# Pool-engine ordering in the late weight preparation of an eight-batch attention and LoRA-expert sandwich kernel, with slot-scheduled threads

A Trainium2 kernel in raw Bass, reviewed for correctness before it was run.

## The reference

~~~python
import numpy as np
import jax
import jax.numpy as jnp
def _softmax(x, axis=-1):
    return jax.nn.softmax(x, axis=axis)
def _gelu(x):
    return jax.nn.gelu(x, approximate=True)
def _silu(x):
    return jax.nn.silu(x)
def _sigmoid(x):
    return jax.nn.sigmoid(x)
def _layernorm(x, axis=-1, eps=1e-05):
    m = jnp.mean(x, axis=axis, keepdims=True)
    v = jnp.var(x, axis=axis, keepdims=True)
    return (x - m) / jnp.sqrt(v + eps)
def _scatter_add(tgt, idx, src, axis=0):
    return tgt.at[idx].add(src)
def _segment_sum(src, seg, n):
    return jax.ops.segment_sum(src, seg, n)
kernel_name = 'mk_sandwich_d1_jaxref_r4_2e9ffb'
def setup_inputs(seed: int=0):
    np.random.seed(seed)
    _w = jnp.asarray
    def _L0_attn_setup():
        import math
        import jax, jax.numpy as jnp
        import numpy as np
        N_HEADS = 16
        D_EMBED = 256
        key = jax.random.key(seed)
        ks = jax.random.split(key, 5)
        b, l, d = (2, 512, D_EMBED)
        return {'x': jax.random.normal(ks[0], (b, l, d), dtype=jnp.float32), 'w_in': jax.random.normal(ks[1], (3 * d, d), dtype=jnp.float32) * 0.02, 'b_in': jax.random.normal(ks[2], (3 * d,), dtype=jnp.float32) * 0.02, 'w_out': jax.random.normal(ks[3], (d, d), dtype=jnp.float32) * 0.02, 'b_out': jax.random.normal(ks[4], (d,), dtype=jnp.float32) * 0.02}
    _L0_attn_in = _L0_attn_setup()
    def _L0_ffn_setup():
        import jax, jax.numpy as jnp
        import numpy as np
        B, S, D, F, E, R = (4, 512, 256, 1024, 8, 4)
        key = jax.random.key(seed)
        ks = jax.random.split(key, 8)
        s_in = 1.0 / np.sqrt(D)
        s_ff = 1.0 / np.sqrt(F)
        return {'hidden_states': jax.random.normal(ks[0], (B, S, D), jnp.float32), 'gate_W': jax.random.normal(ks[1], (E, D), jnp.float32) * s_in, 'gate_b': jnp.zeros((E,), jnp.float32), 'wi_W': jax.random.normal(ks[2], (F, D), jnp.float32) * s_in, 'wi_b': jnp.zeros((F,), jnp.float32), 'wo_W': jax.random.normal(ks[3], (D, F), jnp.float32) * s_ff, 'wo_b': jnp.zeros((D,), jnp.float32), 'lora_A': jax.random.normal(ks[4], (E, R, D), jnp.float32) * s_in, 'lora_B': jax.random.normal(ks[5], (E, F, R), jnp.float32) * 0.02}
    _L0_ffn_in = _L0_ffn_setup()
    _d = {'L0_attn_x': _L0_attn_in['x'], 'L0_attn_w_in': _L0_attn_in['w_in'], 'L0_attn_b_in': _L0_attn_in['b_in'], 'L0_attn_w_out': _L0_attn_in['w_out'], 'L0_attn_b_out': _L0_attn_in['b_out'], 'L0_ffn_gate_W': _L0_ffn_in['gate_W'], 'L0_ffn_gate_b': _L0_ffn_in['gate_b'], 'L0_ffn_wi_W': _L0_ffn_in['wi_W'], 'L0_ffn_wi_b': _L0_ffn_in['wi_b'], 'L0_ffn_wo_W': _L0_ffn_in['wo_W'], 'L0_ffn_wo_b': _L0_ffn_in['wo_b'], 'L0_ffn_lora_A': _L0_ffn_in['lora_A'], 'L0_ffn_lora_B': _L0_ffn_in['lora_B']}
    _x0 = _d['L0_attn_x']
    _d['L0_attn_x'] = jax.random.normal(jax.random.fold_in(jax.random.key(seed), 1), (8, 512, 256), dtype=_x0.dtype)
    del _x0
    return _d
def reference(L0_attn_x, L0_attn_w_in, L0_attn_b_in, L0_attn_w_out, L0_attn_b_out, L0_ffn_gate_W, L0_ffn_gate_b, L0_ffn_wi_W, L0_ffn_wi_b, L0_ffn_wo_W, L0_ffn_wo_b, L0_ffn_lora_A, L0_ffn_lora_B):
    def _L0_attn_ref(x, w_in, b_in, w_out, b_out):
        import math
        import jax, jax.numpy as jnp
        import numpy as np
        N_HEADS = 16
        D_EMBED = 256
        b, l, d = x.shape
        h = N_HEADS
        scale = 1.0 / math.sqrt(d // h)
        x_proj = (x @ w_in.T + b_in).reshape(b, l, h, -1)
        q, k, v = jnp.split(x_proj, 3, axis=-1)
        att = jnp.einsum('blhd,bmhd->blmh', q, k) * scale
        att = jax.nn.softmax(att, axis=2)
        opt = jnp.einsum('blmh,blhd->blhd', att, v).reshape(b, l, d)
        return opt @ w_out.T + b_out
    def _L0_ffn_ref(hidden_states, gate_W, gate_b, wi_W, wi_b, wo_W, wo_b, lora_A, lora_B):
        import jax, jax.numpy as jnp
        import numpy as np
        B, S, D, F, E, R = (4, 512, 256, 1024, 8, 4)
        x = hidden_states
        logits = jnp.einsum('bsd,ed->bse', x, gate_W) + gate_b
        top1 = jnp.argmax(jax.nn.softmax(logits, axis=-1), axis=-1)
        base = jnp.einsum('bsd,fd->bsf', x, wi_W) + wi_b
        out = jnp.zeros_like(x)
        for i in range(lora_A.shape[0]):
            lora = jnp.einsum('bsr,fr->bsf', jnp.einsum('bsd,rd->bsr', x, lora_A[i]), lora_B[i])
            inter = jax.nn.relu(base + lora)
            expert_out = jnp.einsum('bsf,df->bsd', inter, wo_W) + wo_b
            mask = (top1 == i).astype(x.dtype)[..., None]
            out = out + mask * expert_out
        return out
    x = L0_attn_x
    x = x + _layernorm(_L0_attn_ref(_layernorm(x, axis=-1), L0_attn_w_in, L0_attn_b_in, L0_attn_w_out, L0_attn_b_out), axis=-1)
    x = x + _layernorm(_L0_ffn_ref(_layernorm(x, axis=-1), L0_ffn_gate_W, L0_ffn_gate_b, L0_ffn_wi_W, L0_ffn_wi_b, L0_ffn_wo_W, L0_ffn_wo_b, L0_ffn_lora_A, L0_ffn_lora_B), axis=-1)
    return x
_drawn_inputs = setup_inputs
def setup_inputs(seed=0):
    import zlib
    import numpy as np
    out = dict(_drawn_inputs(seed))
    spreads = {'L0_ffn_gate_b': (0.0, 0.1), 'L0_ffn_wi_b': (0.0, 0.1), 'L0_ffn_wo_b': (0.0, 0.1)}
    factors = {}
    for name, (base, spread) in spreads.items():
        noise = np.random.default_rng([zlib.crc32(name.encode()), seed]).standard_normal(out[name].shape)
        drawn = base * np.exp(spread * noise) if base else spread * noise
        out[name] = jnp.asarray(drawn.astype(out[name].dtype))
    for name, factor in factors.items():
        out[name] = (out[name] * factor).astype(out[name].dtype)
    return out
~~~

## The kernel before

This version failed with a data race:

~~~text
RaceCondition: Serialization hazard (Pool instruction with Q7 core 0 reading SBUF partitions 32-47 then Pool instruction with Q7 core 2 reading SBUF partitions 32-47): the earlier instruction is Pool instruction #34 and engine Pool is only synchronized with Pool instructions through #32 when the current instruction issues; two Q7 cores both reading, or both writing, the same 16 SBUF partitions at the same time can corrupt data and hang the Pool engine (seen on trn2 hardware). Make the Pool engine wait for the earlier instruction's completion before it issues the current one.
Earlier instruction:
I-6681 :  PL TensorTensor out=[dt.float32r@lb_r_set+32768:[[1024, 32], [1, 1024]]] in=[dt.float32@y_set+32768:[[1024, 32], [1, 1024]], dt.float32@lb_r_set+32768:[[1024, 32], [1, 1024]]] op=AluOpType.subtract  update:S[s_split_p]++1
Current instruction:
I-6683 :  PL TensorScalarPtr wait:S[s_stat]>=16 out=[dt.float32@nmr_0_set:[[12, 128], [1, 4]]] in=[dt.float32@mv_0_set:[[8, 128], [2, 4]], -1] op0=AluOpType.mult reverse0=False op1=AluOpType.bypass reverse1=False apply_transpose=False is_tensor_scalar_addr=False is_scalar_tensor_tensor=False is_tensor_tensor_scan=False negate_second_output=False  update:S[s_norm]++1
~~~

~~~python
from contextlib import ExitStack
import numpy as np
import concourse.bass as bass
from concourse import mybir
F32 = mybir.dt.float32
F32R = mybir.dt.float32r
ALU = mybir.AluOpType
ACT = mybir.ActivationFunctionType
AX_X = mybir.AxisListType.X
B, L, D, H, F, E, R = 8, 512, 256, 16, 1024, 8, 4
NT = L // 128
EPS = 1e-5
PIECES = 5
XB = 4
GROUPS = 32
class Sem:
    def __init__(self, sem):
        self.sem, self.n = sem, 0
class Queue:
    def __init__(self):
        self.items, self.seen = [], {}
    def do(self, fn, sem=None, by=1):
        if sem is None:
            self.items.append(fn)
            return None
        sem.n += by
        self.items.append(lambda e: fn(e).then_inc(sem.sem, by))
        return (sem, sem.n)
    def wait(self, *points):
        for p in points:
            if p is None:
                continue
            sem, n = p
            if self.seen.get(sem, 0) >= n:
                continue
            self.seen[sem] = n
            self.items.append(lambda e, s=sem.sem, v=n: e.wait_ge(s, v))
    def play(self, e):
        for fn in self.items:
            fn(e)
def sandwich(nc, x, wqk, wv, bqk, wout, wgate, wi, lora, wib, wo, brows, ident, out):
    with ExitStack() as ctx:
        def sb(name, shape, dt=F32):
            return ctx.enter_context(nc.sbuf_tensor(name, shape, dt))
        def sem(name):
            return Sem(ctx.enter_context(nc.semaphore(name)))
        ps = [ctx.enter_context(nc.psum_tensor(f"ps{i}", [128, 2, 512], F32)) for i in range(3)]
        pu = [ctx.enter_context(nc.psum_tensor(f"pu{i}", [128, 512], F32)) for i in range(2)]
        xb = sb("xb", [128, XB, NT, D])
        xn = sb("xn", [128, NT, D])
        xnT = sb("xnT", [128, 2, 2, L], F32R)
        qk = sb("qk", [128, 4, 2, L], F32R)
        stack = sb("stack", [128, PIECES, 2, 2, L], F32R)
        vo = sb("vo", [128, 2, NT, D])
        oT = sb("oT", [128, 2, L])
        y = sb("y", [128, NT, D])
        yT = sb("yT", [128, 2, 2, L], F32R)
        inter = sb("inter", [128, 2, 8, L], F32R)
        wqk_r = sb("wqk_r", [128, 2, 2, 512], F32R)
        wv_r = sb("wv_r", [128, 2, 2, 256], F32R)
        wg_r = sb("wg_r", [128, 2, 2, 40], F32R)
        wi_r = sb("wi_r", [128, 2, 2, F], F32R)
        wo_r = sb("wo_r", [128, 2, 8, D], F32R)
        lb_r = sb("lb_r", [98, F], F32R)
        br_r = sb("br_r", [2, 808], F32R)
        wout_s = sb("wout_s", [128, 2, D])
        bqk_s = sb("bqk_s", [128, 4])
        wg_s = sb("wg_s", [128, 2, 40])
        id_s = sb("id_s", [128, 128])
        ones_r = sb("ones_r", [2, 128], F32R)
        ones = sb("ones", [2, 128])
        halves = sb("halves", [128, NT])
        w8 = sb("w8", [128, NT, E])
        nmax = sb("nmax", [128, 4, 2])
        ssum = sb("ssum", [128, 2, NT, H])
        srec = sb("srec", [128, NT, H])
        sone = sb("sone", [128, NT, H])
        st6 = [sb(f"st6_{i}", [128, NT, 6]) for i in range(2)]
        mv = [sb(f"mv_{i}", [128, NT, 2]) for i in range(2)]
        nmr = [sb(f"nmr_{i}", [128, 3, NT]) for i in range(2)]
        gs = sb("gs", [128, NT, 40])
        g8 = sb("g8", [128, 6, NT, E])
        g1 = sb("g1", [128, 5, NT])
        ml = sb("ml", [128, NT, E, R])
        mh = sb("mh", [128, NT, 32], F32R)
        ms = sb("ms", [128, NT, 98])
        lt_r = sb("lt_r", [98, L], F32R)
        s_w = [sem(f"s_w{i}") for i in range(12)]
        s_x = [sem(f"s_x{i}") for i in range(XB)]
        s_st = [sem(f"s_st{i}") for i in range(PIECES)]
        s_out = [sem(f"s_out{i}") for i in range(XB)]
        s_row = sem("s_row")
        s_const = sem("s_const")
        s_split_v = sem("s_split_v")
        s_split_p = sem("s_split_p")
        s_score = sem("s_score")
        s_max = sem("s_max")
        s_exp = sem("s_exp")
        s_unit = sem("s_unit")
        s_high = sem("s_high")
        s_low = sem("s_low")
        s_stat = sem("s_stat")
        s_norm = sem("s_norm")
        s_ratio = sem("s_ratio")
        s_gate = sem("s_gate")
        s_gexp = sem("s_gexp")
        PE, AC, DV, PO, SP = (Queue() for _ in range(5))
        def load(i, dst, src):
            return SP.do(lambda e: e.dma_start(dst, src), s_w[i], 16)
        free_x = [None] * XB
        x_here = {}
        def load_x(b):
            SP.wait(free_x[b % XB])
            x_here[b] = SP.do(lambda e: e.dma_start(
                xb[:, b % XB], x[b].rearrange("(t p) d -> p t d", p=128)), s_x[b % XB], 16)
        load_x(0)
        wqk_st = oT[:].rearrange("p a b -> p (a b)").rearrange("p (c m) -> p c m", c=2)
        wv_st = y[:, 0:2, :]
        c_wqk = load(0, wqk_st, wqk)
        c_id = load(1, id_s[:], ident)
        c_bqk = load(2, bqk_s[:], bqk)
        c_wv = load(3, wv_st, wv)
        rows_st = xn[0:1, 0:4, :].rearrange("p a b -> p (a b)")[:, 0:808]
        c_rows = load(4, rows_st, brows)
        load_x(1)
        wi_st = vo[:, 1, :, :].rearrange("p a b -> p (a b)")
        wo_st = xb[:, 2:4].rearrange("p x t d -> p (x t d)").rearrange("p (f d) -> p f d", f=8)
        c_wo = load(5, wo_st, wo)
        c_wi0 = load(6, wi_st, wi[:, 0, :])
        c_wg = load(8, wg_s[:], wgate)
        c_wout = load(9, wout_s[:], wout)
        PO.do(lambda e: e.memset(ones[:], 1.0), s_const)
        PO.do(lambda e: e.memset(halves[:], -0.5), s_const)
        for i in range(E):
            PO.do(lambda e, i=i: e.memset(w8[:, :, i:i + 1], float(E - i)), s_const)
        c_const = PO.do(lambda e: e.memset(ms[:, :, 96:98], 1.0), s_const)
        DV.wait(c_const)
        c_ones = DV.do(lambda e: e.tensor_copy(ones_r[:], ones[:]), s_split_v)
        DV.wait(c_wqk)
        for (lo, hi, k) in ((0, 256, 0.25), (256, 512, 1.0)):
            a = DV.do(lambda e, lo=lo, hi=hi, k=k: e.tensor_scalar(
                wqk_r[:, 0, :, lo:hi], wqk_st[:, :, lo:hi], k, None, ALU.mult), s_split_v)
            DV.wait(a)
            c_sqk = DV.do(lambda e, lo=lo, hi=hi, k=k: e.scalar_tensor_tensor(
                wqk_r[:, 1, :, lo:hi], wqk_st[:, :, lo:hi], k, wqk_r[:, 0, :, lo:hi].bitcast(F32),
                ALU.mult, ALU.subtract), s_split_v)
        DV.wait(c_bqk)
        c_bq = DV.do(lambda e: e.tensor_scalar(bqk_s[:, 0:2], bqk_s[:, 0:2], 0.25, None, ALU.mult), s_split_v)
        def split(q, sem_, high, low, whole):
            a = q.do(lambda e: e.tensor_copy(high, whole), sem_)
            q.wait(a)
            return q.do(lambda e: e.tensor_tensor(low, whole, high.bitcast(F32), ALU.subtract), sem_)
        DV.wait(c_wv)
        c_sv = split(DV, s_split_v, wv_r[:, 0], wv_r[:, 1], wv_st)
        DV.wait(c_rows)
        a = DV.do(lambda e: e.tensor_copy(br_r[0:1, :], rows_st), s_split_v)
        DV.wait(a)
        rl = ctx.enter_context(nc.sbuf_tensor("rl", [1, 1024], F32R))
        a = DV.do(lambda e: e.tensor_tensor(rl[:, 0:808], rows_st, br_r[0:1, :].bitcast(F32), ALU.subtract), s_split_v)
        SP.wait(a)
        c_brow = SP.do(lambda e: e.dma_start(br_r[1:2, :].bitcast(F32), rl[:, 0:808].bitcast(F32)), s_row, 16)
        BV, BO, BW, BG = (slice(0, 256), slice(256, 512), slice(512, 768), slice(768, 808))
        late = {}
        def split_late():
            PO.wait(c_wo)
            p = split(PO, s_split_p, wo_r[:, 0], wo_r[:, 1], wo_st)
            free_x[2] = free_x[3] = p
            late["wo"] = p
            PO.wait(c_wi0)
            p0 = split(PO, s_split_p, wi_r[:, 0, 0], wi_r[:, 1, 0], wi_st)
            yield
            SP.wait(p0)
            c = load(7, wi_st, wi[:, 1, :])
            PO.wait(c)
            p = split(PO, s_split_p, wi_r[:, 0, 1], wi_r[:, 1, 1], wi_st)
            SP.wait(p)
            free_v[1].append(p)
            late["wi"] = p
            PO.wait(c_wg)
            late["wg"] = split(PO, s_split_p, wg_r[:, 0], wg_r[:, 1], wg_s[:])
            lst = y[0:98].rearrange("p a b -> p (a b)")
            SP.wait(c_sv)
            c = load(10, lst[0:96], lora)
            c = load(10, lst[96:98], wib)
            PO.wait(c)
            a = PO.do(lambda e: e.tensor_copy(lb_r[:, :], lst), s_split_p)
            PO.wait(a)
            PO.do(lambda e: e.tensor_tensor(rl[:, :], lst[96:97], lb_r[96:97].bitcast(F32), ALU.subtract), s_split_p)
            a = PO.do(lambda e: e.tensor_tensor(lb_r[32:64], lst[32:64], lb_r[32:64].bitcast(F32), ALU.subtract),
                      s_split_p)
            SP.wait(a, c_brow)
            late["lb"] = SP.do(lambda e: e.dma_start(lb_r[97:98].bitcast(F32), rl[:, :].bitcast(F32)), s_row, 16)
            late["y"] = a
            yield
        unit_n = [0]
        unit_free = [[], []]
        evacs = []
        def unit(pe, evac):
            i = unit_n[0] % 2
            unit_n[0] += 1
            PE.wait(*unit_free[i])
            done = pe(pu[i])
            def later():
                unit_free[i] = evac(pu[i], done)
            evacs.append(later)
        def mm(out_, lhsT, rhs, start, stop, sem_=None):
            return PE.do(lambda e: e.matmul(out_, lhsT, rhs, start=start, stop=stop), sem_)
        def three(out_, lT, r, chunks, first=True, last=False, sem_=None):
            n = len(chunks)
            for i, c in enumerate(chunks):
                for j, (a, b_) in enumerate(((0, 0), (0, 1), (1, 0))):
                    end = last and i == n - 1 and j == 2
                    p = mm(out_, lT(a, c), r(b_, c), first and i == 0 and j == 0, end, sem_ if end else None)
            return p
        def transposes(src, c, ready):
            def pe(bank):
                PE.wait(c_id, *ready)
                for t in range(NT):
                    p = PE.do(lambda e, t=t: e.transpose(bank[:, t * 128:(t + 1) * 128],
                                                         src[:, t, c * 128:(c + 1) * 128], id_s[:]),
                              s_unit if t == NT - 1 else None)
                return p
            return pe
        def high_low(high, low, wait_free, got, bias=None, relu=False):
            def evac(bank, done):
                AC.wait(done, *wait_free)
                if relu:
                    h = AC.do(lambda e: e.activation(high, bank[:], ACT.Relu), s_high)
                elif bias is not None:
                    AC.wait(c_bq)
                    h = AC.do(lambda e: e.activation(high, bank[:], ACT.Identity, bias=bias), s_high)
                else:
                    h = AC.do(lambda e: e.activation(high, bank[:], ACT.Copy), s_high)
                DV.wait(h)
                hf = high.bitcast(F32)
                if relu:
                    p = DV.do(lambda e: e.scalar_tensor_tensor(low, bank[:], 0.0, hf, ALU.max, ALU.subtract), s_low)
                elif bias is not None:
                    p = DV.do(lambda e: e.scalar_tensor_tensor(low, bank[:], bias, hf, ALU.add, ALU.subtract), s_low)
                else:
                    p = DV.do(lambda e: e.tensor_tensor(low, bank[:], hf, ALU.subtract), s_low)
                got.append(p)
                return [p]
            return evac
        def stats(i, src, t, ready):
            DV.wait(*ready)
            a = DV.do(lambda e: e.bn_stats(st6[i][:, t, :], src[:, t, :]), s_stat)
            DV.wait(a)
            return DV.do(lambda e: e.bn_aggr(mv[i][:, t, :], st6[i][:, t, :]), s_stat)
        def rstd(i, ready):
            PO.wait(ready, c_const)
            PO.do(lambda e: e.tensor_scalar(nmr[i][:, 0, :], mv[i][:, :, 0], -1.0, None, ALU.mult), s_norm)
            a = PO.do(lambda e: e.tensor_scalar(nmr[i][:, 1, :], mv[i][:, :, 1], EPS, None, ALU.add), s_norm)
            PO.wait(a)
            a = PO.do(lambda e: e.tensor_tensor(nmr[i][:, 2, :], nmr[i][:, 1, :], halves[:], ALU.pow), s_norm)
            PO.wait(a)
            return a
        def norm(i, dst, src, t):
            return PO.do(lambda e: e.tensor_scalar(dst[:, t, :], src[:, t, :], nmr[i][:, 0, t:t + 1],
                                                   nmr[i][:, 2, t:t + 1], ALU.add, ALU.mult), s_norm)
        free_v = [[], []]
        v_here = {}
        piece_here = {}
        piece_free = [None] * PIECES
        xnT_free, xn_free, qk_free = [], [], []
        pre_done = set()
        def pre(b):
            xs = xb[:, b % XB]
            for t in range(NT):
                a = stats(0, xs, t, [x_here[b]] + last_rstd[0])
                if t % 2:
                    yield "go"
            last_rstd[0] = [rstd(0, a)]
            PO.wait(*xn_free)
            n = [norm(0, xn, xs, t) for t in range(NT)][-1]
            yield "go"
            if b:
                yield "go"
            hl = []
            free = list(xnT_free)
            for c in range(2):
                yield "unit"
                unit(transposes(xn, c, [n]), high_low(xnT[:, 0, c], xnT[:, 1, c], free, hl))
            yield "go"
            xn_free[:] = [unit_done(0)]
            got = []
            fr = list(qk_free)
            for m in range(4):
                yield "unit"
                part, c = m // 2, m % 2
                def pe(bank, m=m):
                    PE.wait(*hl, c_sqk)
                    return three(bank[:], lambda a, k: wqk_r[:, a, k, m * 128:(m + 1) * 128],
                                 lambda a, k: xnT[:, a, k, :], (0, 1), last=True, sem_=s_unit)
                unit(pe, high_low(qk[:, 2 * part, c], qk[:, 2 * part + 1, c], fr, got, bias=bqk_s[:, m:m + 1]))
            yield "go"
            last = []
            for j in range(4):
                ring = (4 * b + j) % PIECES
                SP.wait(got[-1], piece_free[ring])
                for p in range(2):
                    s = 2 * j + p
                    for t in range(4):
                        qa, ka = t // 2, 2 + t % 2
                        dst = stack[64 * p + t:64 * p + 64:4, ring].rearrange("p q c l -> p q (c l)")
                        src = qk[s:128:8, qa:ka + 1:ka - qa].rearrange("p q c l -> p q (c l)")
                        z = SP.do(lambda e, dst=dst, src=src: e.dma_start(dst.bitcast(F32), src.bitcast(F32)),
                                  s_st[ring], 16)
                piece_here[4 * b + j] = z
                last.append(z)
                if j == 1 and b:
                    piece_wait.append((4 * b + j, None))
                if j < 3 and b:
                    need = 4 * b + j + 1 - PIECES
                    while need >= 0 and need not in piece_used:
                        yield "go"
                if j < 3 and b:
                    piece_free[(4 * b + j + 1) % PIECES] = piece_used.get(4 * b + j + 1 - PIECES)
            qk_free[:] = last
            for u in range(2):
                yield "unit"
                def pe(bank, u=u):
                    PE.wait(c_sv, c_brow, c_ones)
                    for k in range(2):
                        t = 2 * u + k
                        o = bank[:, k * 256:(k + 1) * 256]
                        three(o, lambda a, c: xnT[:, a, c, t * 128:(t + 1) * 128], lambda a, c: wv_r[:, a, c, :],
                              (0, 1))
                        p = mm(o, ones_r[:], br_r[:, BV], False, True, s_unit)
                    return p
                def evac(bank, done, u=u):
                    AC.wait(done, *free_v[b % 2])
                    p = AC.do(lambda e: e.activation(vo[:, b % 2, 2 * u:2 * u + 2, :].rearrange("p a b -> p (a b)"),
                                                     bank[:], ACT.Copy), s_high)
                    v_here[b] = p
                    return [p]
                unit(pe, evac)
            xnT_free[:] = [unit_done(0)]
            yield "go"
            pre_done.add(b)
        def unit_done(_):
            return (s_unit, s_unit.n)
        last_rstd = [[], []]
        piece_used = {}
        piece_wait = []
        exp_done = {}
        oT_free, y_free, yT_free, inter_free, lt_free = [], [], [], [], []
        def ln_into(b, xs, done):
            for t in range(NT):
                a = stats(1, y, t, [done] + last_rstd[1])
                if t % 2:
                    yield "go"
            rstd(1, a)
            for t in range(NT):
                n = norm(1, y, y, t)
            PO.wait(n)
            for t in range(NT):
                last = PO.do(lambda e, t=t: e.tensor_tensor(xs[:, t, :], xs[:, t, :], y[:, t, :], ALU.add), s_norm)
            last_rstd[1] = [last]
            yield "go"
            yield "go"
        def post(b):
            xs = xb[:, b % XB]
            v = vo[:, b % 2]
            DV.wait(exp_done[b], *last_ratio)
            a = DV.do(lambda e: e.reciprocal(srec[:], ssum[:, b % 2]), s_ratio)
            DV.wait(a)
            a = DV.do(lambda e: e.tensor_tensor(sone[:], ssum[:, b % 2], srec[:], ALU.mult), s_ratio)
            ssum_free[b % 2] = a
            PO.wait(a, v_here[b])
            for t in range(NT):
                vt = v[:, t, :].rearrange("p (h d) -> p h d", h=H)
                o = PO.do(lambda e, vt=vt, t=t: e.tensor_tensor(
                    vt, vt, sone[:, t, :].unsqueeze(2).to_broadcast([128, H, 16]), ALU.mult), s_norm)
            last_ratio[:] = [o]
            yield "go"
            yield "go"
            got = []
            fr = list(oT_free)
            for c in range(2):
                yield "unit"
                def evac(bank, done, c=c):
                    AC.wait(done, *fr)
                    p = AC.do(lambda e: e.activation(oT[:, c, :], bank[:], ACT.Copy), s_high)
                    got.append(p)
                    return [p]
                unit(transposes(v, c, [o]), evac)
            free_v[b % 2] = [unit_done(0)]
            yield "go"
            ys = []
            fr2 = list(y_free)
            for u in range(2):
                yield "unit"
                def pe(bank, u=u):
                    PE.wait(*got, c_wout, c_brow, c_ones)
                    for k in range(2):
                        t = 2 * u + k
                        o_ = bank[:, k * 256:(k + 1) * 256]
                        for c in range(2):
                            mm(o_, oT[:, c, t * 128:(t + 1) * 128], wout_s[:, c, :], c == 0, False)
                        p = mm(o_, ones_r[:], br_r[:, BO], False, True, s_unit)
                    return p
                def evac(bank, done, u=u):
                    AC.wait(done, late["y"], *fr2)
                    p = AC.do(lambda e: e.activation(y[:, 2 * u:2 * u + 2, :].rearrange("p a b -> p (a b)"),
                                                     bank[:], ACT.Copy), s_high)
                    ys.append(p)
                    return [p]
                unit(pe, evac)
            oT_free[:] = [unit_done(0)]
            yield "go"
            yield from ln_into(b, xs, ys[-1])
            for t in range(NT):
                a = stats(1, xs, t, last_rstd[1])
                if t % 2:
                    yield "go"
            rstd(1, a)
            n = [norm(1, y, xs, t) for t in range(NT)][-1]
            last_rstd[1] = [n]
            yield "go"
            yield "go"
            hl = []
            fr = list(yT_free)
            for c in range(2):
                yield "unit"
                unit(transposes(y, c, [n]), high_low(yT[:, 0, c], yT[:, 1, c], fr, hl))
            y_read = unit_done(0)
            yield "go"
            gd = []
            yield "unit"
            def pe(bank):
                PE.wait(*hl, late["wg"])
                for t in range(NT):
                    o_ = bank[:, t * 40:(t + 1) * 40]
                    three(o_, lambda a_, c: yT[:, a_, c, t * 128:(t + 1) * 128], lambda a_, c: wg_r[:, a_, c, :],
                          (0, 1))
                    p = mm(o_, ones_r[:], br_r[:, BG], False, True, s_unit)
                return p
            def evac(bank, done):
                DV.wait(done, *gate_free)
                p = DV.do(lambda e: e.tensor_copy(gs[:].rearrange("p t g -> p (t g)"), bank[:, 0:160]), s_gate)
                gd.append(p)
                return [p]
            unit(pe, evac)
            yield "go"
            def dv(fn):
                p = DV.do(fn, s_gate)
                DV.wait(p)
                return p
            def wide(i):
                return g1[:, i, :].unsqueeze(2).to_broadcast([128, NT, E])
            lg = gs[:, :, 0:8]
            DV.wait(gd[0])
            dv(lambda e: e.tensor_reduce(g1[:, 0, :], lg, AX_X, ALU.max))
            a = dv(lambda e: e.tensor_tensor(g8[:, 0], lg, wide(0), ALU.subtract))
            AC.wait(a)
            ge = AC.do(lambda e: e.activation(g8[:, 1], g8[:, 0], ACT.Exp), s_gexp)
            yield "go"
            DV.wait(ge)
            dv(lambda e: e.tensor_reduce(g1[:, 1, :], g8[:, 1], AX_X, ALU.add))
            dv(lambda e: e.reciprocal(g1[:, 2, :], g1[:, 1, :]))
            dv(lambda e: e.tensor_tensor(g8[:, 2], g8[:, 1], wide(2), ALU.mult))
            dv(lambda e: e.tensor_reduce(g1[:, 3, :], g8[:, 2], AX_X, ALU.max))
            dv(lambda e: e.tensor_tensor(g8[:, 3], g8[:, 2], wide(3), ALU.is_equal))
            dv(lambda e: e.tensor_tensor(g8[:, 4], g8[:, 3], w8[:], ALU.mult))
            dv(lambda e: e.tensor_reduce(g1[:, 4, :], g8[:, 4], AX_X, ALU.max))
            dv(lambda e: e.tensor_tensor(g8[:, 5], g8[:, 4], wide(4), ALU.is_equal))
            DV.wait(*ml_free)
            dv(lambda e: e.tensor_tensor(ml[:], gs[:, :, 8:40].rearrange("p t (e r) -> p t e r", e=E),
                                         g8[:, 5].unsqueeze(3).to_broadcast([128, NT, E, R]), ALU.mult))
            mlf = ml[:].rearrange("p t e r -> p t (e r)")
            dv(lambda e: e.tensor_copy(mh[:], mlf))
            for k in range(2):
                dv(lambda e, k=k: e.tensor_copy(ms[:, :, 32 * k:32 * k + 32], mh[:].bitcast(F32)))
            a = dv(lambda e: e.tensor_tensor(ms[:, :, 64:96], mlf, mh[:].bitcast(F32), ALU.subtract))
            gate_free[:] = [a]
            yield "go"
            yield "unit"
            lt = []
            def pe(bank):
                PE.wait(a)
                for t in range(NT):
                    p = PE.do(lambda e, t=t: e.transpose(bank[0:98, t * 128:(t + 1) * 128], ms[:, t, :], id_s[:]),
                              s_unit if t == NT - 1 else None)
                ml_free[:] = [p]
                return p
            def evac(bank, done):
                AC.wait(done, *lt_free)
                p = AC.do(lambda e: e.activation(lt_r[:], bank[0:98, :], ACT.Copy), s_high)
                lt.append(p)
                return [p]
            unit(pe, evac)
            yield "go"
            got = []
            fr = list(inter_free)
            for f in range(8):
                yield "unit"
                def pe(bank, f=f):
                    PE.wait(*lt, late["wi"], late["lb"])
                    three(bank[:], lambda a_, c: wi_r[:, a_, c, f * 128:(f + 1) * 128],
                          lambda a_, c: yT[:, a_, c, :], (0, 1))
                    return mm(bank[:], lb_r[:, f * 128:(f + 1) * 128], lt_r[:], False, True, s_unit)
                unit(pe, high_low(inter[:, 0, f, :], inter[:, 1, f, :], fr, got, relu=True))
            yT_free[:] = lt_free[:] = [unit_done(0)]
            yield "go"
            ys = []
            for u in range(2):
                yield "unit"
                def pe(bank, u=u):
                    PE.wait(got[-1], late["wo"])
                    for k in range(2):
                        t = 2 * u + k
                        o_ = bank[:, k * 256:(k + 1) * 256]
                        three(o_, lambda a_, f: inter[:, a_, f, t * 128:(t + 1) * 128],
                              lambda a_, f: wo_r[:, a_, f, :], range(8))
                        p = mm(o_, ones_r[:], br_r[:, BW], False, True, s_unit)
                    return p
                def evac(bank, done, u=u):
                    AC.wait(done, y_read)
                    p = AC.do(lambda e: e.activation(y[:, 2 * u:2 * u + 2, :].rearrange("p a b -> p (a b)"),
                                                     bank[:], ACT.Copy), s_high)
                    ys.append(p)
                    return [p]
                unit(pe, evac)
                if u == 0:
                    yield "go"
            inter_free[:] = [unit_done(0)]
            yield "go"
            yield from ln_into(b, xs, ys[-1])
            y_free[:] = list(last_rstd[1])
            SP.wait(last_rstd[1][0])
            free_x[b % XB] = SP.do(lambda e: e.dma_start(out[b].rearrange("(t p) d -> p t d", p=128), xs),
                                   s_out[b % XB], 16)
            stores.append(free_x[b % XB])
        last_ratio, gate_free, ml_free, stores = [], [], [], []
        ssum_free = [None, None]
        score_done, max_done, group_exp = {}, {}, {}
        def where(g):
            b, k = divmod(g, GROUPS)
            return b, k // 8, k % 8 // 2, k % 2
        def scores(g):
            b, j, t, c = where(g)
            piece = 4 * b + j
            PE.wait(piece_here[piece])
            if g >= 3:
                PE.wait(group_exp[g - 3])
            bank = ps[g % 3]
            ring = piece % PIECES
            for p in range(2):
                q = slice(64 * p, 64 * p + 64)
                z = PE.do(lambda e, p=p, q=q: e.matmul(bank[:, p, :], stack[q, ring, 0, c, t * 128:(t + 1) * 128],
                                                       stack[q, ring, 1, c, :], start=True, stop=True),
                          s_score if p else None)
            score_done[g] = z
            if k_last(g):
                piece_used[piece] = z
                if piece + PIECES < 4 * (b + 1) or True:
                    piece_free[ring] = z
        def k_last(g):
            return g % 8 == 7
        def maxima(g):
            DV.wait(score_done[g])
            if g >= 4:
                DV.wait(group_exp[g - 4])
            max_done[g] = DV.do(lambda e: e.tensor_reduce(nmax[:, g % 4, :], ps[g % 3][:], AX_X, ALU.max,
                                                          negate=True), s_max)
        def exps(g):
            b, j, t, c = where(g)
            AC.wait(max_done[g], ssum_free[b % 2] if g % GROUPS == 0 else None)
            for p in range(2):
                h = 8 * c + 2 * j + p
                z = AC.do(lambda e, p=p, h=h: e.activation(ps[g % 3][:, p, :], ps[g % 3][:, p, :], ACT.Exp,
                                                           bias=nmax[:, g % 4, p:p + 1],
                                                           accum_out=ssum[:, b % 2, t, h:h + 1]), s_exp)
            group_exp[g] = z
            exp_done[b] = z
        threads = []
        def slot(g):
            attn = g is not None
            total = B * GROUPS
            if attn and g + 2 < total:
                scores(g + 2)
            if attn and g + 1 < total:
                maxima(g + 1)
            now, evacs[:] = evacs[:], []
            for fn in now:
                fn()
            if attn:
                exps(g)
            granted = False
            for th in list(threads):
                if th["want"] == "unit":
                    if granted:
                        continue
                    granted = True
                try:
                    th["want"] = next(th["gen"])
                except StopIteration:
                    threads.remove(th)
        def start(gen):
            threads.append({"gen": gen, "want": "go"})
        def late_thread():
            for _ in split_late():
                yield "go"
        start(pre(0))
        while 0 not in pre_done:
            slot(None)
        load_x_next = 2
        scores(0)
        scores(1)
        maxima(0)
        start(late_thread())
        for g in range(B * GROUPS):
            b, k = divmod(g, GROUPS)
            if k == 0:
                if b:
                    start(post(b - 1))
                if b + 1 < B:
                    start(pre(b + 1))
            if k == 8 and load_x_next < B and load_x_next <= b + 2:
                load_x(load_x_next)
                load_x_next += 1
            if k == GROUPS - 3 and b + 1 < B:
                while (b + 1) not in pre_done or any(4 * (b + 1) + j not in piece_here for j in range(4)):
                    side_only()if False else None
                    break
            slot(g)
        start(post(B - 1))
        while threads or evacs:
            slot(None)
        SP.wait(*stores)
        block = ctx.enter_context(nc.Block())
        @block.sync
        def _(e):
            SP.play(e)
        @block.tensor
        def _(e):
            PE.play(e)
        @block.scalar
        def _(e):
            AC.play(e)
        @block.vector
        def _(e):
            DV.play(e)
        @block.gpsimd
        def _(e):
            PO.play(e)
def kernel(L0_attn_x, L0_attn_w_in, L0_attn_b_in, L0_attn_w_out, L0_attn_b_out, L0_ffn_gate_W, L0_ffn_gate_b,
           L0_ffn_wi_W, L0_ffn_wi_b, L0_ffn_wo_W, L0_ffn_wo_b, L0_ffn_lora_A, L0_ffn_lora_B):
    import concourse.bacc as bacc
    from concourse.bass_utils import run_bass_kernel_spmd
    def arr(a):
        return np.asarray(a)
    def chunks(wT):
        k, n = wT.shape
        return np.ascontiguousarray(wT.reshape(k // 128, 128, n).transpose(1, 0, 2))
    w_in = arr(L0_attn_w_in).reshape(H, 3, 16, D)
    b_in = arr(L0_attn_b_in).reshape(H, 3, 16)
    w5 = w_in.reshape(2, 8, 3, 16, D).transpose(2, 0, 3, 1, 4)
    b5 = b_in.reshape(2, 8, 3, 16).transpose(2, 0, 3, 1)
    wqk = chunks(w5[0:2].reshape(512, D).T)
    bqk = np.ascontiguousarray(b5[0:2].reshape(4, 128).T)
    wv = chunks(w_in[:, 2].reshape(256, D).T)
    bv = b_in[:, 2].reshape(256)
    wout = chunks(arr(L0_attn_w_out).T)
    lora_a = arr(L0_ffn_lora_A).reshape(E * R, D)
    wgate = chunks(np.concatenate([arr(L0_ffn_gate_W), lora_a]).T)
    wi = chunks(arr(L0_ffn_wi_W).T)
    wo = chunks(arr(L0_ffn_wo_W).T)
    lora_b = np.transpose(arr(L0_ffn_lora_B), (0, 2, 1)).reshape(E * R, F)
    lora = np.concatenate([lora_b, lora_b, lora_b])
    wib = np.stack([arr(L0_ffn_wi_b)] * 2)
    brows = np.concatenate([bv, arr(L0_attn_b_out), arr(L0_ffn_wo_b), arr(L0_ffn_gate_b),
                            np.zeros(E * R, np.float32)])[None, :]
    ins = {"x": arr(L0_attn_x), "wqk": wqk, "wv": wv, "bqk": bqk, "wout": wout, "wgate": wgate, "wi": wi,
           "lora": lora, "wib": wib, "wo": wo, "brows": brows, "ident": np.eye(128, dtype=np.float32)}
    nc = bacc.Bacc("TRN2", target_bir_lowering=False, num_devices=1)
    arrays, aps = {}, []
    for name, a in ins.items():
        a = np.ascontiguousarray(a)
        arrays["in_" + name] = a
        aps.append(nc.dram_tensor("in_" + name, a.shape, mybir.dt.from_np(a.dtype), kind="ExternalInput").ap())
    aps.append(nc.dram_tensor("out_y", (B, L, D), F32, kind="ExternalOutput").ap())
    sandwich(nc, *aps)
    r = run_bass_kernel_spmd(nc, [arrays], core_ids=[0])
    return r.results[0]["out_y"]
~~~

## The change

The kernel runs attention, layer norms and a top-1 LoRA-expert feed-forward over eight batches. Raw engine queues are filled by one generator-based scheduler, so that one batch's projections and another's feed-forward fill the gaps between score groups. This version makes the Pool engine wait for its two partition-offset subtractions in the late weight preparation, the `rl` row and `lb_r[32:64]`. Later full-height Pool instructions then cannot meet them on another Q7 core.

~~~diff
--- before.py
+++ after.py
@@ -184,11 +184,13 @@
             c = load(10, lst[96:98], wib)
             PO.wait(c)
             a = PO.do(lambda e: e.tensor_copy(lb_r[:, :], lst), s_split_p)
             PO.wait(a)
-            PO.do(lambda e: e.tensor_tensor(rl[:, :], lst[96:97], lb_r[96:97].bitcast(F32), ALU.subtract), s_split_p)
+            a = PO.do(lambda e: e.tensor_tensor(rl[:, :], lst[96:97], lb_r[96:97].bitcast(F32), ALU.subtract), s_split_p)
+            PO.wait(a)
             a = PO.do(lambda e: e.tensor_tensor(lb_r[32:64], lst[32:64], lb_r[32:64].bitcast(F32), ALU.subtract),
                       s_split_p)
+            PO.wait(a)
             SP.wait(a, c_brow)
             late["lb"] = SP.do(lambda e: e.dma_start(lb_r[97:98].bitcast(F32), rl[:, :].bitcast(F32)), s_row, 16)
             late["y"] = a
             yield
~~~

## The check

The check is the build for the chip, then a run in the instruction-level simulator with its race detector on. The run must end, and the outputs must be finite and agree with the reference within bounds. The ways it can end:

A. it passes
B. a data race: two accesses to the same memory (SBUF, PSUM or DRAM) that nothing orders, a PSUM bank conflict among them
C. a semaphore race: a wait that different increments can meet, or an increment or clear that is not ordered with a wait and can change what the wait sees
D. deadlock or hang: instructions wait on each other for ever, whether the build finds the cycle, the simulator stops, or the run times out
E. NaN or inf turns up in an output or on the way
F. wrong values: finite, but they differ from the reference by more than the check allows
G. a read of memory that was never written or still holds another tile's data, or an access out of bounds
H. the build refuses the kernel: no space, an operand or instruction that the hardware rules do not allow, or a check of the builder such as low-precision accumulation
I. the chip stops the program with an error

## The review, before the run

**The edit.** The reported pair was the `lb_r[32:64]` subtraction against `rstd(0)` of `pre(1)`. Both offset subtractions now take a point on `s_split_p`, and Pool waits on each before it issues anything else. The Trainium skill's GPSIMD Engine Reference says program order does not hold the Q7 cores against each other, so a completion wait is the right remedy. No other Pool instruction starts above partition 0. This hazard is closed.

**Deadlock.** Every wait names a point created earlier in generation order, and each queue is filled in that order. That order is itself a legal execution, so no cycle exists.

**Scores.** `scores(g)` waits `group_exp[g - 3]`, `maxima(g)` waits the scores and `group_exp[g - 4]`, and `exps(g)` waits `max_done[g]`. The three `ps` pairs and four `nmax` slots are safe.

**Units.** One unit is granted per slot and its evacuation runs in the next slot. `unit_free` is therefore set before buffer `i` returns. ACT reads the bank before DVE through `DV.wait(h)`.

**Stack ring.** Each piece waits for the last score of the piece five earlier, and the `need` loop ensures that point exists for all but the first piece of a batch, where the start slot of `pre` does. Safe.

**Semaphores.** DMA waits use full totals, and the two loads on `s_w[10]` are waited at 32. Safe.

**Layouts and numerics.** Head order, the high/low stacking, the 98 rows of `lb_r` and the PSUM start flags agree. `sone` is about 1, as the reference's einsum implies.

**Length of `post`.** This place deserves the least trust. `post` yields 18 units and 24 gos, so its final store is generated on its 43rd step. `post(0)` starts at g=32 and has priority over `pre(2)`, so `free_x[0]` is set at g=74. `GROUPS` is only 32, so `post(1)` starts at g=64 while `post(0)` is still running.

**`xb`.** `if k == 8 and load_x_next < B and load_x_next <= b + 2` calls `load_x(4)` before slot 72. There `SP.wait(free_x[b % XB])` sees `free_x[0]`, which is still None, so nothing is waited for.
- SP's previous wait is in `pre(2)`, for the score that frees piece 6, generated at slot 53. SP can therefore start the load of `x[4]` into `xb[:, 0]` from about that time.
- `post(0)` generates its final `xs[:, t, :] + y[:, t, :]` on Pool at slot 72 and stores `xs` at 74.
- Pool never waits on that load's `s_x[0]`, and the load never waits on Pool. A DMA write and a Pool read and write of the same bytes are unordered. The values would be wrong as well.

**`y`.** `post(1)` loses units to `post(0)` at slots 67 and 69, and copies `fr2 = list(y_free)` at slot 71.
- `y_free` is filled only at slot 74, so `fr2` is empty.
- At slot 73, `AC.wait(done, late["y"], *fr2)` lets ACT write `y[:, 0:2]`.
- Pool's in-place norm and add of `post(0)` on `y` were generated at slot 72. PE's `done` descends from Pool only through the `sone` multiply at slot 64. ACT's latest `max_done` was generated at slot 71. Neither covers slot 72, so this is a second unordered pair.

**Earlier faults.** Nothing from g=2 to 71 looks unordered. `vo` is guarded by `free_v`, `oT` by `oT_free`, the second write of `y` in one `post` by `y_read`, and `ms` by `ml_free`. The build accepted the previous version, and the edit adds only waits.

Chances: A 4%, B 88%, C 2%, D 1%, E 1%, F 2%, G 1%, H 0.5%, I 0.5%.

Forecast: B

## The result

The version failed with a data race.

~~~text
RaceCondition: Single-core race (core 0)
WRITE(y) without proper synchronization with prior op WRITE(y) which is Pool instruction #85, but this WRITE is only synchronized with Pool instructions through #81.
Prior Instruction I-6760 :  PL TensorScalarPtr wait:S[s_norm]>=57 out=[dt.float32@y_set:[[1024, 128], [1, 256]]] in=[dt.float32@y_set:[[1024, 128], [1, 256]], dt.float32@nmr_1_set:[[12, 128], [1, 1]], dt.float32@nmr_1_set+8:[[12, 128], [1, 1]]] op0=AluOpType.add reverse0=False op1=AluOpType.mult reverse1=False apply_transpose=False is_tensor_scalar_addr=False is_scalar_tensor_tensor=False is_tensor_tensor_scan=False negate_second_output=False  update:S[s_norm]++1
Current Instruction I-3968 : ACT Activation wait:S[s_unit]>=60 out=[dt.float32@y_set:[[1024, 128], [1, 512]]] in=[dt.float32@pu1_set:[[512, 128], [1, 512]], 0, 1, 0] func=ActivationFunctionType.Copy  update:S[s_high]++1
~~~

## The repair

A later version passed the same check. Against the failing version:

~~~diff
--- before.py
+++ after.py
@@ -54,6 +54,7 @@
         vo = sb("vo", [128, 2, NT, D])
         oT = sb("oT", [128, 2, L])
         y = sb("y", [128, NT, D])
+        y2 = sb("y2", [128, NT, D])
         yT = sb("yT", [128, 2, 2, L], F32R)
         inter = sb("inter", [128, 2, 8, L], F32R)
         wqk_r = sb("wqk_r", [128, 2, 2, 512], F32R)
@@ -75,9 +76,9 @@
         ssum = sb("ssum", [128, 2, NT, H])
         srec = sb("srec", [128, NT, H])
         sone = sb("sone", [128, NT, H])
-        st6 = [sb(f"st6_{i}", [128, NT, 6]) for i in range(2)]
-        mv = [sb(f"mv_{i}", [128, NT, 2]) for i in range(2)]
-        nmr = [sb(f"nmr_{i}", [128, 3, NT]) for i in range(2)]
+        st6 = [sb(f"st6_{i}", [128, NT, 6]) for i in range(3)]
+        mv = [sb(f"mv_{i}", [128, NT, 2]) for i in range(3)]
+        nmr = [sb(f"nmr_{i}", [128, 3, NT]) for i in range(3)]
         gs = sb("gs", [128, NT, 40])
         g8 = sb("g8", [128, 6, NT, E])
         g1 = sb("g1", [128, 5, NT])
@@ -155,7 +156,7 @@
         DV.wait(c_rows)
         a = DV.do(lambda e: e.tensor_copy(br_r[0:1, :], rows_st), s_split_v)
         DV.wait(a)
-        rl = ctx.enter_context(nc.sbuf_tensor("rl", [1, 1024], F32R))
+        rl = inter[0:1, 0, 0:2, :].rearrange("p a b -> p (a b)")
         a = DV.do(lambda e: e.tensor_tensor(rl[:, 0:808], rows_st, br_r[0:1, :].bitcast(F32), ALU.subtract), s_split_v)
         SP.wait(a)
         c_brow = SP.do(lambda e: e.dma_start(br_r[1:2, :].bitcast(F32), rl[:, 0:808].bitcast(F32)), s_row, 16)
@@ -268,6 +269,8 @@
         pre_done = set()
         def pre(b):
             xs = xb[:, b % XB]
+            while b not in x_here:
+                yield "go"
             for t in range(NT):
                 a = stats(0, xs, t, [x_here[b]] + last_rstd[0])
                 if t % 2:
@@ -310,14 +313,10 @@
                                   s_st[ring], 16)
                 piece_here[4 * b + j] = z
                 last.append(z)
-                if j == 1 and b:
-                    piece_wait.append((4 * b + j, None))
                 if j < 3 and b:
                     need = 4 * b + j + 1 - PIECES
                     while need >= 0 and need not in piece_used:
                         yield "go"
-                if j < 3 and b:
-                    piece_free[(4 * b + j + 1) % PIECES] = piece_used.get(4 * b + j + 1 - PIECES)
             qk_free[:] = last
             for u in range(2):
                 yield "unit"
@@ -342,23 +341,22 @@
             pre_done.add(b)
         def unit_done(_):
             return (s_unit, s_unit.n)
-        last_rstd = [[], []]
+        last_rstd = [[], [], []]
         piece_used = {}
-        piece_wait = []
         exp_done = {}
         oT_free, y_free, yT_free, inter_free, lt_free = [], [], [], [], []
-        def ln_into(b, xs, done):
+        def ln_into(i, y, xs, done):
             for t in range(NT):
-                a = stats(1, y, t, [done] + last_rstd[1])
+                a = stats(i, y, t, [done] + last_rstd[i])
                 if t % 2:
                     yield "go"
-            rstd(1, a)
+            rstd(i, a)
             for t in range(NT):
-                n = norm(1, y, y, t)
+                n = norm(i, y, y, t)
             PO.wait(n)
             for t in range(NT):
                 last = PO.do(lambda e, t=t: e.tensor_tensor(xs[:, t, :], xs[:, t, :], y[:, t, :], ALU.add), s_norm)
-            last_rstd[1] = [last]
+            last_rstd[i] = [last]
             yield "go"
             yield "go"
         def post(b):
@@ -411,7 +409,7 @@
                 unit(pe, evac)
             oT_free[:] = [unit_done(0)]
             yield "go"
-            yield from ln_into(b, xs, ys[-1])
+            yield from ln_into(1, y, xs, ys[-1])
             for t in range(NT):
                 a = stats(1, xs, t, last_rstd[1])
                 if t % 2:
@@ -421,12 +419,14 @@
             last_rstd[1] = [n]
             yield "go"
             yield "go"
+            while b and b - 1 not in wi_done:
+                yield "go"
             hl = []
             fr = list(yT_free)
             for c in range(2):
                 yield "unit"
                 unit(transposes(y, c, [n]), high_low(yT[:, 0, c], yT[:, 1, c], fr, hl))
-            y_read = unit_done(0)
+            y_free[:] = [unit_done(0)]
             yield "go"
             gd = []
             yield "unit"
@@ -493,6 +493,10 @@
                 return [p]
             unit(pe, evac)
             yield "go"
+            operands[b] = (lt, xs)
+            post_done.add(b)
+        def feed(b):
+            lt, xs = operands[b]
             got = []
             fr = list(inter_free)
             for f in range(8):
@@ -504,6 +508,7 @@
                     return mm(bank[:], lb_r[:, f * 128:(f + 1) * 128], lt_r[:], False, True, s_unit)
                 unit(pe, high_low(inter[:, 0, f, :], inter[:, 1, f, :], fr, got, relu=True))
             yT_free[:] = lt_free[:] = [unit_done(0)]
+            wi_done.add(b)
             yield "go"
             ys = []
             for u in range(2):
@@ -518,8 +523,8 @@
                         p = mm(o_, ones_r[:], br_r[:, BW], False, True, s_unit)
                     return p
                 def evac(bank, done, u=u):
-                    AC.wait(done, y_read)
-                    p = AC.do(lambda e: e.activation(y[:, 2 * u:2 * u + 2, :].rearrange("p a b -> p (a b)"),
+                    AC.wait(done, *last_rstd[2])
+                    p = AC.do(lambda e: e.activation(y2[:, 2 * u:2 * u + 2, :].rearrange("p a b -> p (a b)"),
                                                      bank[:], ACT.Copy), s_high)
                     ys.append(p)
                     return [p]
@@ -528,12 +533,13 @@
                     yield "go"
             inter_free[:] = [unit_done(0)]
             yield "go"
-            yield from ln_into(b, xs, ys[-1])
-            y_free[:] = list(last_rstd[1])
-            SP.wait(last_rstd[1][0])
+            yield from ln_into(2, y2, xs, ys[-1])
+            SP.wait(last_rstd[2][0])
             free_x[b % XB] = SP.do(lambda e: e.dma_start(out[b].rearrange("(t p) d -> p t d", p=128), xs),
                                    s_out[b % XB], 16)
             stores.append(free_x[b % XB])
+            feed_done.add(b)
+        operands, post_done, wi_done, feed_done = {}, set(), set(), set()
         last_ratio, gate_free, ml_free, stores = [], [], [], []
         ssum_free = [None, None]
         score_done, max_done, group_exp = {}, {}, {}
@@ -556,8 +562,7 @@
             score_done[g] = z
             if k_last(g):
                 piece_used[piece] = z
-                if piece + PIECES < 4 * (b + 1) or True:
-                    piece_free[ring] = z
+                piece_free[ring] = z
         def k_last(g):
             return g % 8 == 7
         def maxima(g):
@@ -591,6 +596,8 @@
                 exps(g)
             granted = False
             for th in list(threads):
+                if not th["ready"]():
+                    continue
                 if th["want"] == "unit":
                     if granted:
                         continue
@@ -599,8 +606,11 @@
                     th["want"] = next(th["gen"])
                 except StopIteration:
                     threads.remove(th)
-        def start(gen):
-            threads.append({"gen": gen, "want": "go"})
+        def start(gen, ready=lambda: True):
+            threads.append({"gen": gen, "want": "go", "ready": ready})
+        def start_post(b):
+            start(post(b), lambda: b == 0 or b - 1 in post_done)
+            start(feed(b), lambda: b in post_done and (b == 0 or b - 1 in feed_done))
         def late_thread():
             for _ in split_late():
                 yield "go"
@@ -616,18 +626,18 @@
             b, k = divmod(g, GROUPS)
             if k == 0:
                 if b:
-                    start(post(b - 1))
+                    start_post(b - 1)
                 if b + 1 < B:
                     start(pre(b + 1))
-            if k == 8 and load_x_next < B and load_x_next <= b + 2:
+            if load_x_next < B and "wo" in late and (load_x_next < XB or load_x_next - XB in feed_done):
                 load_x(load_x_next)
                 load_x_next += 1
             if k == GROUPS - 3 and b + 1 < B:
-                while (b + 1) not in pre_done or any(4 * (b + 1) + j not in piece_here for j in range(4)):
-                    side_only()if False else None
-                    break
+                while b + 1 not in pre_done:
+                    print("idle slot", b)
+                    slot(None)
             slot(g)
-        start(post(B - 1))
+        start_post(B - 1)
         while threads or evacs:
             slot(None)
         SP.wait(*stores)
~~~

## Which parts matter

Each of these was run through the same check:

- only the part of the repair at lines 57 to 158 (from `yT = sb("yT", [128, 2, 2, L], F32R)`) of the failing version: failed with a data race, as before

## Why

**The fault.** It was already in the version before; the edit does not touch these lines. `y` has two users in each `post`, and consecutive `post` threads overlap. `post(b)` writes `y` early, in the attention output copy, and again late, in the feed-forward copy. The late values then go through an in-place norm and an add on Pool. Only the end of the thread publishes this, with `y_free[:] = list(last_rstd[1])`. The next thread samples the list earlier, with `fr2 = list(y_free)`, and an empty list means no wait.

**The slots.** `post(0)` starts at slot 32 and has first claim on units.
- It generates its last `ln_into` norms and adds at slot 72 and sets `y_free` at slot 74.
- `post(1)` starts at slot 64. It yields its units to `post(0)` at slots 67 and 69, and samples the empty `y_free` at slot 71.
- At slot 72 it issues its first output-projection unit. At slot 73 it generates the ACT copy under `AC.wait(done, late["y"], *fr2)`.

**The message, counted out.**
- `s_norm` receives 7 from `pre(0)`, 7 from `pre(1)`, 4 and 7 from `post(0)` and `pre(2)`, 11 and 7 from `post(0)`, 4 from `post(1)` and 7 from `pre(3)`. That is 54. The last `rstd` of `post(0)` makes it 57, so `wait:S[s_norm]>=57` sits on the t=0 norm of that `ln_into`.
- `s_unit` receives 55 in all from `pre(0)`, `pre(1)`, `pre(2)` and `post(0)`. Two `vo` transposes of `post(1)`, one `xn` transpose unit of `pre(3)` and the projection's two increments make 60. It is the 46th unit, hence `pu1`.
- Pool #85 is that norm and #81 is the last norm of `pre(3)`, counting a constant offset of 5 that also fits #34 and #32 of the earlier message. ACT reaches #81 because the `xn` transposes of `pre(3)` at slot 71 wait for that norm and precede the projection on PE. Nothing takes it to #85.

**What cures it.** The feed-forward copy and its norm move to `y2`, with their own third set of `st6`, `mv` and `nmr`. The `y2` copy waits `*last_rstd[2]`, and `feed_done` keeps the feeds in turn.

Among the batch threads, `y` now belongs to `post` alone. Each `post` after the first starts only when `b - 1 in post_done`. `y_free[:] = [unit_done(0)]` is set before that, and it names the transposes that read `y`, which follow Pool's last write. The sample is no longer too early, so this is a real ordering and not a silenced check.

**Other lines.** The part from `yT = sb("yT"...` to `rl` (the buffers and the new home of `rl`) was run alone and failed as before. It only makes room.

`load_x_next - XB in feed_done` and `while b not in x_here` close a second hole. At g=72 `load_x(4)` finds `free_x[0]` still None, while the final adds of `post(0)` on the same `xb` slot are unordered with the load. Those adds come after #85 in Pool's order, so it fits that `y` was reported first.

`wi_done` guards `yT` and `lt_r` between split threads. The idle-slot loop guards `piece_here`. Removing `piece_wait`, the second `piece_free` assignment and `or True` is tidying.

**Not settled.** No run shows the `xb` hole failing by itself, nor a smaller repair. Keeping a single `y` and starting `post(b)` only after `post(b-1)` has ended (not run) would not do by itself, even with the load gated on the store: 43 steps against 32 slots let the posts fall behind, and `pre` could then refill `vo[:, b % 2]` before a late `post` has read it.

## On a chip

Yes: ACT could overwrite `y[:, 0:2]` while Pool still norms it or adds it into `xs`, giving wrong outputs that depend on timing. The Trainium skill's page "Trainium Architecture — The Big Picture" says engines run in parallel and unsynchronised access to the same memory is a real hazard. No chip run is shown.

## The review in hindsight

The review forecast B and named the very pair the tool reported: the ACT copy at slot 73 into `y[:, 0:2]` against the in-place norm at slot 72. The deciding step was counting the length of `post` against `GROUPS`, which showed that `y_free` is sampled at slot 71 and filled only at 74.

One sentence is wrong in detail: "PE's `done` descends from Pool only through the `sone` multiply at slot 64". The first transpose unit of `pre(3)` is granted at slot 71, before the projection unit of slot 72. It carries `PE.wait(c_id, *ready)` on the norm of slot 66. ACT is therefore covered through `s_norm` 54, the #81 of the message. That still stops short of slot 72, so the conclusion stands.

The review put the `xb` hole first, and the tool reported `y` first. Pool's order is consistent with that: the norms precede the adds that touch `xb`.

## What to carry to other kernels

When a "free" point is a Python list or slot sampled at generation time, an empty or None entry silently means no wait. Count the steps of each scheduled thread against the interval at which the next one starts, and check that every point is published before it is sampled. Repairing the first reported race may only let the run reach the next overlap, as here, so trace later loop trips too.
